# A change to a kernel

A Trainium2 kernel in raw Bass. Each change is traced through the code before it is run; then its result is given, and at the end why.

## The inputs

From the reference program:

~~~python
kernel_name = 'mk_seq_preln_d1_jaxref_r4_b1bb38'
~~~

The reference program's inputs, by name, type and shape:

~~~text
L0_attn_q_x: float32 [4, 2048, 256]
L0_attn_ln1_w: float32 [256]
L0_attn_ln1_b: float32 [256]
L0_attn_wq: float32 [256, 256]
L0_attn_bq: float32 [256]
L0_attn_wk: float32 [256, 256]
L0_attn_bk: float32 [256]
L0_attn_wv: float32 [256, 256]
L0_attn_bv: float32 [256]
L0_attn_wo: float32 [256, 256]
L0_attn_bo: float32 [256]
L0_attn_ln2_w: float32 [256]
L0_attn_ln2_b: float32 [256]
L0_attn_fc_w: float32 [256, 1024]
L0_attn_fc_b: float32 [1024]
L0_attn_proj_w: float32 [1024, 256]
L0_attn_proj_b: float32 [256]
L0_ffn_gate_w: float32 [8, 256]
L0_ffn_gate_b: float32 [8]
L0_ffn_expert_w: float32 [8, 256, 256]
L0_ffn_expert_b: float32 [8, 256]
~~~

## The kernel

This version passes the check below. Parts that the changes do not touch are left out, as marked.

~~~python
import numpy as np
from contextlib import ExitStack
import concourse.bass as bass
from concourse import mybir
BATCH, SEQ, D = 4, 2048, 256
H, HD = 16, 16
MLP = 4 * D
E = 8
TOP = 2
P = 128
NC = D // P
NM = MLP // P
T = 512
SUB = T // P
TILES = BATCH * SEQ // T
PER_BATCH = SEQ // T
RING = 4
XRING = 4
X2RING = 2
SLOTS = 4
NQ = 4
QT = T // NQ
HALF = QT // 2
TB = 4
TA = 2 * TB
GG = QT // TA
RG = 4
HG = GG // 2
ROUNDS = GG // RG
K_PARTS, Q_PARTS = (0, 1, 0), (0, 0, 1)
KP = HD * len(K_PARTS)
TERMS = tuple(zip(K_PARTS, Q_PARTS))
EPS = 1e-5
DEN_EPS = 1e-6
LAG = {"L": 0, "DS": 0, "D1": 0, "X": 0, "D2": 0, "K0": 1, "K1": 1, "VL": 1, "VT": 1, "B0": 1, "B9": 1, "Y": 2, "N": 2, "A2": 2, "R": 2,
       "H": 2, "J7": 3, "JA": 3, "XS": 4, "J2": 4, "Z": 4, "E": 4, "F1": 7, "F3": 7, "FX": 7, "XL": 8, "F2": 8}
FULL = ["L", "XS", "XL", "M1", "K0", "J2", "Y", "M2", "DS", "M3", "Z", "D1", "F2", "M4", "VL", "X", "E", "J7", "N", "D2", "K1", "A2",
        "R", "F1", "F3", "FX", "VT", "B0", "H", "B9", "JA"]
HEAD = ["L", "XS", "XL", "M1", "K0", "J2", "Y", "M2", "DS", "M3", "Z", "D1", "F2", "M4", "VL", "E", "X", "J7", "G", "N", "D2", "K1", "A2",
        "R", "F1", "F3", "FX", "VT", "B0", "H", "B9", "JA"]
def of_round(r):
    return "BC" if r[0] == "M" else r[0], int(r[1]) - 1
def rounds(name):
    out = {}
    for r in range(ROUNDS):
        c, b = {
            "pq_full0": (1, 0), "pq_free0": (1, 0), "pq_full1": (1, 0), "pq_free1": (1, 0), "rest_ready": (2, 0),
            "pt_free0": (0, r % 2 == 0), "pt_free1": (0, r % 2 == 1), "am_used": (0, 1),
            "ps_full0": (0, 2 * (r < ROUNDS - 1)), "ps_free0": (0, 2 * (r < ROUNDS - 1)),
            "ps_full1": (0, 2 * (r < ROUNDS - 1)), "ps_free1": (0, 2 * (r < ROUNDS - 1)),
            "nd_out": (0, 16 * (r == ROUNDS - 1)), "num_in": (0, 48 * (r == ROUNDS - 1)),
        }[name]
        out.update({f"B{r + 1}": int(b), f"C{r + 1}": c, f"M{r + 1}": int(b) + c})
    return out
INC = {
    "pt_full0": {"W1": 1, "WS": 1, "X": 1, "D2": 1, "VT": 1, "H": 1, "G": 1},
    "pt_free0": {"W1": 1, "WS": 1, "X": 1, "D2": 1, "VT": 1, "H": 1, "G": 1, **rounds("pt_free0")},
    "pt_full1": {"X": 1, "D2": 1, "VT": 1, "H": 1},
    "pt_free1": {"X": 1, "D2": 1, "VT": 1, "H": 1, **rounds("pt_free1")},
    "pq_full0": {"D2": 1, "F1": 1, "F3": 1, **rounds("pq_full0")},
    "pq_free0": {"D2": 1, "F1": 1, "F3": 1, **rounds("pq_free0")},
    "pq_full1": {"D2": 1, "F1": 1, "F3": 1, **rounds("pq_full1")},
    "pq_free1": {"D2": 1, "F1": 1, "F3": 1, **rounds("pq_free1")},
    "am_used": rounds("am_used"),
    "ps_full0": {"B0": 1, "B9": 1, "D2": 1, "A2": 1, "E": 1, "F2": 1, **rounds("ps_full0")},
    "ps_free0": {"B0": 1, "B9": 1, "D2": 1, "A2": 1, "E": 1, "F2": 1, **rounds("ps_free0")},
    "ps_full1": {"B0": 1, "B9": 1, "D2": 1, "A2": 1, "E": 1, "F2": 1, **rounds("ps_full1")},
    "ps_free1": {"B0": 1, "B9": 1, "D2": 1, "A2": 1, "E": 1, "F2": 1, **rounds("ps_free1")},
    "pj_full0": {"J7": 1}, "pj_free0": {"JA": 1}, "pj_full1": {"J7": 1}, "pj_free1": {"JA": 1},
    "x_in": {"L": 16},
    "x2_out": {"XS": 16}, "x2_in": {"XL": 16},
    "var_ready": {"DS": 1, "A2": 1}, "rstd_ready": {"DS": 1, "A2": 1},
    "varz_ready": {"J2": 1}, "rstdz_ready": {"J2": 1},
    "xhat_ready": {"D1": 1},
    "f_ready": {"D2": 2 * NC}, "hi_ready": {"D2": 2 * NC}, "lo_ready": {"D2": 2 * NC},
    "q_out": {"D2": 32}, "k_out": {"D2": 32}, "v_out": {"D2": 16},
    "kq_in0": {"K0": 192}, "kq_in1": {"K1": 192}, "v_in": {"VL": 32 * NQ},
    "nd_out": rounds("nd_out"), "num_in": rounds("num_in"),
    "attnT_ready": {"N": 1},
    "y_ready": {"Y": 1}, "yb_ready": {"Y": 1}, "s_ready": {"P": 1, "A2": 1},
    "h_ready": {"R": 1}, "rest_ready": rounds("rest_ready"), "h_round": {"H": NC},
    "z_ready": {"Z": 1},
    "pool_ready": {"G": 1}, "logit_ready": {"G": 1}, "gexp_ready": {"G": 1}, "gate_ready": {"G": 1},
    "acc_ready": {"P": 1, "F1": 2, "F3": 2},
    "out_stored": {"P": 16, "F2": 16},
    "dve_chain": {"N": 3, "DS": 2, "A2": 2, "J2": 2, "G": 13},
    "xw_in": {"P": 16, "FX": 32 * E}, "x_mm": {"P": 1, "FX": 2 * E}, "x_ge": {"P": 1, "FX": 2 * E},
    "x_sum": {"P": 1, "FX": 2 * E},
    "choice_ready": {"G": 1}, "chosen_in": {"P": 16, "G": 64},
    "pool_chain": {"Y": 1},
}
class Place:
    def __init__(self, stage, i, base, rates):
        self.stage, self.i, self.base, self.rates = stage, i, base, rates
        self.t = i - LAG[stage] if stage in LAG else None
    def at(self, name, more=0):
        value = self.base.get(name, 0) + more
        for index, rate in self.rates:
            if rate.get(name, 0):
                value = index * rate[name] + value
        return value
def total(stages):
    out = {}
    for name, by in INC.items():
        out[name] = sum(by.get(s, 0) for s in stages)
    return out
def plus(a, b, times=1):
    return {k: a.get(k, 0) + times * b.get(k, 0) for k in INC}
def walk(eng, run):
    base = total(["P"])
    def stages(names, i, rates):
        nonlocal base
        for s in names:
            run(Place(s, i, base, rates))
            base = plus(base, total([s]))
    def loop(lo, hi, names):
        nonlocal base
        rate = total(names)
        at = base
        with eng.Fori(0, hi - lo) as k:
            stages(names, k + lo, [(k, rate)])
        base = plus(at, rate, hi - lo)
    first = ["L", "DS", "D1", "X", "D2"]
    second = ["K0", "K1", "VL", "VT", "B0", "B9"]
    late = ["XS", "J2", "Z", "E"]
    last = ["XL", "F1", "F3", "FX", "F2"]
    def without(names, *out):
        return [s for s in names if s not in out]
    stages(["DS"], 0, [])
    stages(["L"], 1, [])
    stages(["D1", "W1", "X", "D2"], 0, [])
    stages(["DS", "D1", "VL", "K0", "K1", "X", "D2", "WS", "VT", "B0", "B9"], 1, [])
    stages([s.replace("M", "B") for s in without(FULL, "J7", "JA", *late, *last)], 2, [])
    stages(without(FULL, *late, *last), 3, [])
    loop(4, 7, without(FULL, *last))
    stages(without(HEAD, "XL", "F2"), 7, [])
    loop(8, 11, FULL)
    stages(HEAD, 11, [])
    loop(12, 15, FULL)
    stages(HEAD, 15, [])
    stages(without(FULL, *first), 16, [])
    stages(without(FULL, *first, *second), 17, [])
    stages(["XS", "XL", "C1", "J2", "C2", "Z", "C3", "F2", "C4", "J7", "E", "F1", "F3", "FX", "JA"], 18, [])
    stages(["XS", "XL", "J2", "Z", "F2", "E", "G", "F1", "F3", "FX"], 19, [])
    loop(20, 23, ["XL", "F2", "F1", "F3", "FX"])
    stages(["XL", "F2"], 23, [])
def build(nc, x, wqkv, wo, fcw, pjw, gw, ew, eb, cols, rows, ident_d, mask_d, out):
    f32 = mybir.dt.float32
    f32r = mybir.dt.float32r
    ALU = mybir.AluOpType
    ACT = mybir.ActivationFunctionType
    AX = mybir.AxisListType.X
    ctx = ExitStack()
    with ctx:
        def sb(name, shape, dt=f32):
            return ctx.enter_context(nc.sbuf_tensor(name, shape, dt))
        def sem(name):
            return ctx.enter_context(nc.semaphore(name))
        w_qkv = sb("w_qkv", [P, 3, NC, D])
        w_o = sb("w_o", [P, 2, NC, D], f32r)
        w_fc = sb("w_fc", [P, 2, NC, MLP], f32r)
        w_pj = sb("w_pj", [P, 2, NM, D], f32r)
        w_g = sb("w_g", [P, NC, E])
        w_e = sb("w_e", [P, TOP, NC, D])
        b_e = sb("b_e", [P, TOP + 1, NC])
        NCOL = 4 * NC + 3 * NC + NM
        col = sb("col", [P, NCOL])
        ln1w, ln1b, ln2w, ln2b = (col[:, NC * n:NC * (n + 1)] for n in range(4))
        b_qkv = col[:, 8:8 + 3 * NC]
        b_fc = col[:, 8 + 3 * NC:8 + 3 * NC + NM]
        row = sb("row", [P, 2 * D + 2 * E])
        ident = sb("ident", [P, P])
        mask = sb("mask", [P, P])
        mhalf = sb("mhalf", [P, 2 * SUB])
        x_sb = sb("x_sb", [P, XRING, SUB, D])
        x2_sb = sb("x2_sb", [P, X2RING, SUB, D])
        zT = sb("zT", [P, RING, NC, T])
        w_pj32 = zT[:, 0:2].rearrange("p r c t -> p (r c t)").rearrange("p (m d) -> p m d", d=D)
        w_fc32 = zT[:, 2:4].rearrange("p r c t -> p (r c t)").rearrange("p (c m) -> p c m", c=NC)
        pooled = sb("pooled", [P, NC, RING])
        mv1 = sb("mv1", [P, RING, SUB, 2])
        rs1 = sb("rs1", [P, RING, 2, SUB])
        stat = sb("stat", [P, SUB, 6])
        mv = sb("mv", [P, SUB, 2])
        var2 = sb("var2", [P, 2, SUB])
        rs = sb("rs", [P, SUB])
        mvz = sb("mvz", [P, SUB, 2])
        varz = sb("varz", [P, SUB])
        rsz = sb("rsz", [P, SUB])
        xhat = sb("xhat", [P, SUB, D])
        hn = sb("hn", [P, SUB, D])
        z = hn
        w_o32 = x2_sb[:, 0, 0:NC]
        xhT = sb("xhT", [P, NC, T])
        gelub = xhT
        hT = sb("hT", [P, 2, NC, T], f32r)
        attnT = hT
        fq = xhat[:, :, :].rearrange("p s d -> p (s d)").rearrange("p (c t) -> p c t", c=NC)
        fk = hn[:, :, :].rearrange("p s d -> p (s d)").rearrange("p (c t) -> p c t", c=NC)
        feat_v = sb("feat_v", [P, NC, T])
        out_sb = sb("out_sb", [P, SUB, D])
        acc = sb("acc", [P, NC, T])
        ge, ge3 = feat_v, xhT
        hidden = sb("hidden", [P, SLOTS, 2, T], f32r)
        kq = sb("kq", [P, 2, 2, 2 * H * HALF], f32r)
        kd, qd = kq[:, 0], kq[:, 1]
        vb = sb("vb", [P, NQ * GG, 2 * HD])
        am = sb("am", [P, 4, 512])
        expb, relub = am[:, 0:2], am[:, 2:4]
        nd = sb("nd", [P, NC + 2, T])
        ot = sb("ot", [P, H, QT])
        vd = ot
        w_x = nd[:, NC + 1].rearrange("p (c d) -> p c d", c=NC)
        num, den = nd[:, 0:NC], nd[:, NC]
        x1 = sb("x1", [P, SUB, D])
        pb128 = sb("pb128", [P, NC, P])
        den_eps = sb("den_eps", [P, 1])
        zero = sb("zero", [1, P], mybir.dt.bfloat16)
        held_at = sb("held_at", [P, 1])
        held_act = sb("held_act", [P, 2])
        g8 = sb("g8", [P, 11, E])
        LOGIT, TOP8, SHIFTED, EXP, CHOSEN, GATE, RANK, RANK8, REST, ONE = range(10)
        gs = sb("gs", [P, 4])
        gtop = sb("gtop", [P, TOP])
        choice = sb("choice", [P, 4])
        choice_i = ctx.enter_context(nc.sbuf_tensor("choice_i", [P, 4], mybir.dt.int32))
        pt = [ctx.enter_context(nc.psum_tensor(f"pt{n}", [P, 512], f32)) for n in range(2)]
        pq = [ctx.enter_context(nc.psum_tensor(f"pq{n}", [P, 512], f32)) for n in range(2)]
        ps = [ctx.enter_context(nc.psum_tensor(f"ps{n}", [P, 512], f32)) for n in range(2)]
        pj = [ctx.enter_context(nc.psum_tensor(f"pj{n}", [P, 512], f32)) for n in range(2)]
        qk_dram = [nc.dram_tensor(f"scratch_{n}", (2, 2, 2 * NQ, D, HALF), f32, kind="Internal").ap() for n in "qk"]
        x2_dram = nc.dram_tensor("scratch_x2", (TILES, P, SUB, D), f32, kind="Internal").ap()
        v_dram = nc.dram_tensor("scratch_v", (D, T), f32, kind="Internal").ap()
        nd_dram = nc.dram_tensor("scratch_nd", (NQ, 2 * HD, H, QT), f32, kind="Internal").ap()
        S = {name: sem(name) for name in INC}
        w_in = [sem(f"w_in{n}") for n in range(9)]
        fold_done = sem("fold_done")
        const_done = sem("const_done")
        x0_in = sem("x0_in")
        split_done = sem("split_done")
        x_t = x.rearrange("(n s p) d -> n p s d", s=SUB, p=P)
        out_t = out.rearrange("(n s p) d -> n p s d", s=SUB, p=P)
        block = ctx.enter_context(nc.Block())
        held = sem("held")
        def waiter(eng, own=False):
            def wait(name, value):
                if not isinstance(value, int) or value > 0:
                    eng.wait_ge(S[name], value)
                    if own and not isinstance(value, int):
                        eng.sem_inc(held, 1)
            return wait
        def qk_bank(j):
            return (ps[j], f"ps_full{j}") if j < NC else (pt[j - NC], f"pt_full{j - NC}")
        def more_chosen(eng):
            return eng.value_load(choice_i[0:1, TOP:TOP + 1], min_val=0, max_val=1)
        @block.sync
        def _(sp):
            wait = waiter(sp, own=True)
            sp.dma_start(x_sb[:, 0], x_t[0]).then_inc(x0_in, 16)
            for n, (dst, src) in enumerate([
                (ident[:, :], ident_d), (col[:, :], cols), (w_qkv[:, :, :, :], wqkv), (row[:, :], rows),
                (mask[:, :], mask_d), (w_fc32, fcw), (w_o32, wo), (w_pj32, pjw),
                (w_g[:, :, :], gw),
            ]):
                sp.dma_start(dst, src).then_inc(w_in[n], 16)
            def run(p):
                at = p.at
                if p.stage == "L":
                    for u in range(2):
                        wait(f"pj_free{u}", at(f"pj_free{u}"))
                    sp.dma_start(x_sb[:, p.t % XRING], x_t[p.t]).then_inc(S["x_in"], 16)
                if p.stage == "XS":
                    for u in range(2):
                        wait(f"pj_free{u}", at(f"pj_free{u}"))
                    sp.dma_start(x2_dram[p.t], x2_sb[:, p.t % X2RING]).then_inc(S["x2_out"], 16)
                if p.stage == "XL":
                    wait("x2_out", at("x2_out"))
                    wait("out_stored", at("out_stored"))
                    sp.dma_start(out_sb[:, :, :], x2_dram[p.t]).then_inc(S["x2_in"], 16)
                if p.stage == "D2":
                    for n, c in enumerate("qk"):
                        for m in range(NC):
                            wait("lo_ready", at("lo_ready", NC * n + m + 1))
                            sp.dma_start(qk_dram[n][p.t % 2].rearrange("w u (c p) t -> c p (w u) t", p=P)[m],
                                         hidden[:, NC * n + m].bitcast(f32).rearrange("p w (u t) -> p (w u) t", t=HALF)
                                         ).then_inc(S[f"{c}_out"], 16)
                if p.stage == "VL":
                    wait("v_out", at("v_out"))
                    wait("nd_out", at("nd_out"))
                    if isinstance(p.t, int) and p.t == 0:
                        sp.wait_ge(const_done, 4)
                    for j in range(NQ):
                        src = v_dram.rearrange("(h d) (j b t) -> j b d h t", d=HD, j=NQ, b=2)
                        for b in range(2):
                            sp.dma_start(vd[j:NQ * HD:NQ, H // 2 * b:H // 2 * (b + 1)], src[j, b]).then_inc(S["v_in"], 16)
                if p.stage in ("K0", "K1"):
                    for b in range(2):
                        wait(f"ps_full{b}", at(f"ps_full{b}"))
                    half = int(p.stage[1])
                    for c in "qk":
                        wait(f"{c}_out", at(f"{c}_out"))
                    for n, dst, parts in ((0, qd, Q_PARTS), (1, kd, K_PARTS)):
                        src = qk_dram[n][p.t % 2].rearrange("w (f g b) (d h) t -> w f b d g (h t)", f=2, g=2, h=H)
                        for f in range(2):
                            for r, w in enumerate(parts):
                                lo = 64 * f + r
                                sp.dma_start(dst[lo:lo + KP:len(parts), half].bitcast(f32).rearrange("p (g x) -> p g x", g=2),
                                             src[w, f, half]).then_inc(S[f"kq_in{half}"], 16)
                if p.stage in ("B4", "M4"):
                    wait("pt_free0", at("pt_free0"))
                    wait("pt_free1", at("pt_free1", 1))
                    sp.dma_start(nd_dram.rearrange("j e h t -> (j e) (h t)"), ot[:, :, :].rearrange("p h t -> p (h t)")
                                 ).then_inc(S["nd_out"], 16)
                    wait("attnT_ready", at("attnT_ready"))
                    wait("nd_out", at("nd_out", 16))
                    for c, dst in ((0, num[:, 0]), (1, num[:, 1]), (2, den)):
                        src = nd_dram[:, P // H * c:P // H * (c + 1)].rearrange("j e h t -> (e h) j t")
                        sp.dma_start(dst.rearrange("p (j t) -> p j t", j=NQ), src).then_inc(S["num_in"], 16)
                if p.stage == "FX":
                    wait("choice_ready", at("choice_ready"))
                    more = more_chosen(sp)
                    with sp.If(more > 0):
                        with sp.Fori(0, E) as e:
                            sp.wait_ge(S["x_sum"], at("x_sum", 2 * e))
                            sp.sem_inc(held, 1)
                            sp.dma_start(w_x, ew[:, e]).then_inc(S["xw_in"], 16)
                            sp.dma_start(b_e[:, TOP], eb[:, e]).then_inc(S["xw_in"], 16)
                    with sp.Else():
                        sp.sem_inc(S["xw_in"], 32 * E)
                if p.stage == "F2":
                    for u in range(2):
                        wait(f"ps_free{u}", at(f"ps_free{u}", 1))
                    sp.dma_start(out_t[p.t], out_sb[:, :, :]).then_inc(S["out_stored"], 16)
            walk(sp, run)
            sp.wait_ge(S["out_stored"], 16 * (TILES + 1))
        @block.gpsimd
        def _(pool):
            wait = waiter(pool)
            nc.gpsimd.memset(mhalf[:, :], -0.5).then_inc(const_done, 1)
            nc.gpsimd.memset(vd[:, :, :], 0.0).then_inc(const_done, 1)
            nc.gpsimd.memset(vb[:, :, :], 1.0).then_inc(const_done, 1)
            nc.gpsimd.memset(held_act[:, :], 0.0).then_inc(const_done, 1)
            nc.gpsimd.memset(zero[:, :], 0.0).then_inc(const_done, 1)
            for j in range(NQ):
                nc.gpsimd.memset(den_eps[32 * j:32 * (j + 1)], DEN_EPS).then_inc(const_done, 1)
                pool.wait_ge(const_done, 6 + 2 * j)
                nc.gpsimd.memset(den_eps[32 * j:32 * j + HD], 0.0).then_inc(const_done, 1)
            pool.wait_ge(const_done, 5 + 2 * NQ)
            pool.wait_ge(w_in[3], 16)
            pool.sem_inc(S["s_ready"], 1)
            pool.sem_inc(S["acc_ready"], 1)
            pool.sem_inc(S["out_stored"], 16)
            for name in ("x_mm", "x_ge", "x_sum"):
                pool.sem_inc(S[name], 1)
            pool.sem_inc(S["xw_in"], 16)
            pool.sem_inc(S["chosen_in"], 16)
            def rows_of(lo):
                return row[:, lo:lo + D].unsqueeze(1).broadcast_to([P, SUB, D])
            def run(p):
                at = p.at
                if p.stage == "DS":
                    wait("var_ready", at("var_ready", 1))
                    nc.gpsimd.tensor_tensor(rs1[:, p.t % RING], var2[:, :, :],
                                            mhalf[:, :].rearrange("p (a s) -> p a s", a=2), ALU.pow).then_inc(S["rstd_ready"], 1)
                if p.stage == "Y":
                    wait("y_ready", at("y_ready", 1))
                    nc.gpsimd.tensor_tensor(x1[:, :, :], x1[:, :, :], rows_of(0), ALU.add).then_inc(S["yb_ready"], 1)
                    slot = x_sb[:, p.t % XRING]
                    nc.gpsimd.tensor_tensor(slot, slot, rows_of(D), ALU.add).then_inc(S["pool_chain"], 1)
                if p.stage == "A2":
                    slot = x_sb[:, p.t % XRING]
                    wait("var_ready", at("var_ready", 1))
                    nc.gpsimd.tensor_tensor(rs[:, :], var2[:, 0], mhalf[:, 0:SUB], ALU.pow).then_inc(S["rstd_ready"], 1)
                    for b in range(2):
                        wait(f"ps_free{b}", at(f"ps_free{b}", 1))
                    wait("pool_chain", at("pool_chain"))
                    pool.sem_inc(held, 1)
                    nc.gpsimd.tensor_tensor(slot, slot, x1[:, :, :], ALU.add).then_inc(S["s_ready"], 1)
                if p.stage == "J2":
                    wait("varz_ready", at("varz_ready", 1))
                    nc.gpsimd.tensor_tensor(rsz[:, :], varz[:, :], mhalf[:, 0:SUB], ALU.pow).then_inc(S["rstdz_ready"], 1)
            walk(pool, run)
        @block.scalar
        def _(act):
            wait = waiter(act)
            act.wait_ge(fold_done, 1)
            act.wait_ge(const_done, 5 + 2 * NQ)
            def run(p):
                at = p.at
                if p.stage == "X":
                    wait("rest_ready", at("rest_ready"))
                    wait("acc_ready", at("acc_ready"))
                    for c in range(NC):
                        wait(f"pt_full{c}", at(f"pt_full{c}", 1))
                        nc.scalar.activation(xhT[:, c], pt[c][:, :], ACT.Identity).then_inc(S[f"pt_free{c}"], 1)
                if p.stage == "D2":
                    nc.scalar.activation(held_act[:, 1:2], held_act[:, 0:1], ACT.Exp)
                    wait("acc_ready", at("acc_ready"))
                    wait("v_out", at("v_out"))
                    for m in range(NC):
                        wait(f"pq_full{m}", at(f"pq_full{m}", 1))
                        nc.scalar.activation(feat_v[:, m], pq[m][:, :], ACT.Identity,
                                             bias=b_qkv[:, 2 * NC + m:2 * NC + m + 1]).then_inc(S[f"pq_free{m}"], 1)
                    wait("v_in", at("v_in"))
                    for m in range(NC):
                        wait(f"pq_free{m}", at(f"pq_free{m}", 1))
                    act.dma_start(v_dram.rearrange("(c p) t -> p c t", p=P), feat_v[:, :, :]).then_inc(S["v_out"], 16)
                    wait("am_used", at("am_used"))
                    def rounded(j):
                        wait("f_ready", at("f_ready", j + 1))
                        src = (fq, fk)[j // NC][:, j % NC]
                        nc.scalar.activation(hidden[:, j, 0], src, ACT.Identity).then_inc(S["hi_ready"], 1)
                    for j in range(2 * NC):
                        bank, full = qk_bank(j)
                        wait(full, at(full, 1))
                        wait("f_ready", at("f_ready", max(j - 1, 0)))
                        nc.scalar.activation(expb[:, j % 2], bank[:, :], ACT.Exp, bias=b_qkv[:, j:j + 1])
                        nc.scalar.activation(relub[:, j % 2], bank[:, :], ACT.Relu,
                                             bias=b_qkv[:, j:j + 1]).then_inc(S[full.replace("full", "free")], 1)
                        if j:
                            rounded(j - 1)
                    rounded(2 * NC - 1)
                if p.stage == "VT":
                    for u in range(2):
                        wait(f"pt_full{u}", at(f"pt_full{u}", 1))
                        src = pt[u][:, :].rearrange("p (g d j) -> p j g d", d=HD, j=NQ)
                        dst = vb[:, :, :].rearrange("p (j g) e -> p j g e", j=NQ)[:, :, GG // 2 * u:GG // 2 * (u + 1), 0:HD]
                        nc.scalar.activation(dst, src, ACT.Identity).then_inc(S[f"pt_free{u}"], 1)
                if p.stage == "H":
                    for c in range(NC):
                        wait(f"pt_full{c}", at(f"pt_full{c}", 1))
                        nc.scalar.activation(hT[:, 0, c], pt[c][:, :], ACT.Identity).then_inc(S["h_round"], 1)
                if p.stage[0] in "BCM" and p.stage not in ("B0", "B9"):
                    parts, r = of_round(p.stage)
                    for u in range(2):
                        if "C" in parts:
                            m = 2 * r + u
                            wait(f"pq_full{u}", at(f"pq_full{u}", 1))
                            if m == 0:
                                wait("acc_ready", at("acc_ready"))
                                wait("q_out", at("q_out"))
                                wait("k_out", at("k_out"))
                            wait("rest_ready", at("rest_ready", u - 1 if r else 0))
                            nc.scalar.activation(gelub[:, u], pq[u][:, :], ACT.Gelu, bias=b_fc[:, m:m + 1])
                            nc.scalar.activation(hidden[:, m % SLOTS, 0], pq[u][:, :], ACT.Gelu,
                                                 bias=b_fc[:, m:m + 1]).then_inc(S[f"pq_free{u}"], 1)
                        if "B" in parts and u == 0:
                            wait("am_used", at("am_used", 1))
                            dst = ot[:, :, :].rearrange("p h (b a g) -> p b g h a", b=2, g=HG)
                            src = pt[r % 2][:, :].rearrange("p (g h a) -> p g h a", g=RG, h=H)
                            nc.scalar.activation(dst[:, r // 2, RG * (r % 2):RG * (r % 2 + 1)], src, ACT.Identity,
                                                 bias=den_eps[:, :]).then_inc(S[f"pt_free{r % 2}"], 1)
                if p.stage == "E":
                    for c in range(NC):
                        wait(f"ps_full{c}", at(f"ps_full{c}", 1))
                        nc.scalar.activation(zT[:, p.t % RING, c], ps[c][:, :], ACT.Identity,
                                             accum_out=pooled[:, c, bass.ds(p.t % RING, 1)]).then_inc(S[f"ps_free{c}"], 1)
                if p.stage == "G":
                    wait("logit_ready", at("logit_ready", 1))
                    nc.scalar.activation(g8[:, EXP], g8[:, SHIFTED], ACT.Exp).then_inc(S["gexp_ready"], 1)
                    wait("acc_ready", at("acc_ready"))
                    wait("x_sum", at("x_sum"))
                    wait("choice_ready", at("choice_ready", 1))
                    act.sem_inc(held, 1)
                    for n in range(TOP):
                        e = act.value_load(choice_i[0:1, n:n + 1], min_val=0, max_val=E - 1)
                        act.dma_start(w_e[:, n], ew[:, e]).then_inc(S["chosen_in"], 16)
                        act.dma_start(b_e[:, n], eb[:, e]).then_inc(S["chosen_in"], 16)
                if p.stage in ("F1", "F3"):
                    if p.stage == "F3":
                        nc.scalar.activation(held_act[:, 1:2], held_act[:, 0:1], ACT.Gelu)
                    e = 0 if p.stage == "F1" else 1
                    if e == 0:
                        wait("v_out", at("v_out"))
                    wait("chosen_in", at("chosen_in"))
                    wait("acc_ready", at("acc_ready"))
                    for m in range(NC):
                        wait(f"pq_full{m}", at(f"pq_full{m}", 1))
                        nc.scalar.activation((ge, ge3)[e][:, m], pq[m][:, :], ACT.Gelu,
                                             bias=b_e[:, e, m:m + 1]).then_inc(S[f"pq_free{m}"], 1)
                if p.stage == "FX":
                    more = more_chosen(act)
                    with act.If(more > 0):
                        wait("acc_ready", at("acc_ready"))
                        wait("v_out", at("v_out"))
                        with act.Fori(0, E) as e:
                            for m in range(NC):
                                act.wait_ge(S["x_mm"], at("x_mm", 2 * e + m + 1))
                                nc.scalar.activation(ge[:, m], pq[m][:, :], ACT.Gelu,
                                                     bias=b_e[:, TOP, m:m + 1]).then_inc(S["x_ge"], 1)
                    with act.Else():
                        act.sem_inc(S["x_ge"], 2 * E)
            walk(act, run)
        @block.vector
        def _(dve):
            wait = waiter(dve)
            def run(p):
                at = p.at
                links = [0]
                def link(ins):
                    links[0] += 1
                    ins.then_inc(S["dve_chain"], 1)
                    wait("dve_chain", at("dve_chain", links[0]))
                def transposed():
                    wait("pt_full0", at("pt_full0"))
                    wait("pt_full1", at("pt_full1"))
                def hold():
                    nc.vector.memset(held_at[:, :], 0.0)
                def stats(src, into):
                    hold()
                    for s in range(SUB):
                        last = nc.vector.bn_stats(stat[:, s], src[:, s])
                    link(last)
                    hold()
                    for s in range(SUB):
                        last = nc.vector.bn_aggr(into[:, s], stat[:, s])
                    link(last)
                def normed(dst, src, mean, rstd):
                    for s in range(SUB):
                        last = nc.vector.tensor_scalar(dst[:, s], src[:, s], mean(s), rstd(s), ALU.subtract, ALU.mult)
                    return last
                if p.stage in ("DS", "D1", "Y"):
                    slot = p.t % XRING
                    m1 = mv1[:, p.t % RING]
                    r1 = rs1[:, p.t % RING]
                if p.stage == "DS":
                    if isinstance(p.t, int) and p.t == 0:
                        dve.wait_ge(x0_in, 16)
                    wait("x_in", at("x_in"))
                    stats(x_sb[:, slot], mv)
                    nc.vector.tensor_copy(m1, mv[:, :, :])
                    nc.vector.tensor_scalar(var2[:, 0], mv[:, :, 1], 1.0 + EPS, EPS * EPS, ALU.mult, ALU.add)
                    nc.vector.tensor_scalar(var2[:, 1], mv[:, :, 1], EPS, None, ALU.add).then_inc(S["var_ready"], 1)
                if p.stage == "D1":
                    wait("rstd_ready", at("rstd_ready"))
                    transposed()
                    wait("lo_ready", at("lo_ready"))
                    normed(xhat, x_sb[:, slot], lambda s: m1[:, s, 0:1], lambda s: r1[:, 0, s:s + 1]).then_inc(S["xhat_ready"], 1)
                if p.stage == "W1":
                    dve.wait_ge(w_in[1], 16)
                    dve.wait_ge(const_done, 4)
                    wait("pt_full0", at("pt_full0", 1))
                    nc.vector.tensor_tensor(b_qkv, b_qkv, pt[0][:, 0:3 * NC], ALU.add).then_inc(S["pt_free0"], 1)
                    for n in range(3):
                        for c in range(NC):
                            last = nc.vector.tensor_scalar(w_qkv[:, n, c], w_qkv[:, n, c], ln1w[:, c:c + 1], None, ALU.mult)
                    last.then_inc(fold_done, 1)
                if p.stage == "WS":
                    wait("pt_full0", at("pt_full0", 1))
                    nc.vector.tensor_tensor(b_fc, b_fc, pt[0][:, 0:NM], ALU.add).then_inc(S["pt_free0"], 1)
                    for c in range(NC):
                        last = nc.vector.tensor_scalar(w_fc32[:, c], w_fc32[:, c], ln2w[:, c:c + 1], None, ALU.mult)
                    last.then_inc(fold_done, 1)
                    dve.wait_ge(fold_done, 2)
                    dve.wait_ge(w_in[3], 16)
                    dve.wait_ge(w_in[4], 16)
                    dve.wait_ge(w_in[6], 16)
                    dve.wait_ge(w_in[7], 16)
                    for n, (w, w32) in enumerate(((w_o, w_o32), (w_fc, w_fc32), (w_pj, w_pj32))):
                        nc.vector.tensor_copy(w[:, 0], w32).then_inc(split_done, 1)
                        dve.wait_ge(split_done, 2 * n + 1)
                        nc.vector.tensor_tensor(w[:, 1], w32, w[:, 0].bitcast(f32), ALU.subtract).then_inc(split_done, 1)
                if p.stage == "D2":
                    def rest(j):
                        wait("hi_ready", at("hi_ready", j + 1))
                        src = (fq, fk)[j // NC][:, j % NC]
                        nc.vector.tensor_tensor(hidden[:, j, 1], src, hidden[:, j, 0].bitcast(f32),
                                                ALU.subtract).then_inc(S["lo_ready"], 1)
                    for j in range(2 * NC):
                        _, full = qk_bank(j)
                        free = full.replace("full", "free")
                        wait(free, at(free, 1))
                        nc.vector.scalar_tensor_tensor((fq, fk)[j // NC][:, j % NC], expb[:, j % 2], 1.0, relub[:, j % 2],
                                                       ALU.min, ALU.add).then_inc(S["f_ready"], 1)
                        if j:
                            rest(j - 1)
                    rest(2 * NC - 1)
                def masked(h, k):
                    for b in range(2):
                        wait(f"ps_full{b}", at(f"ps_full{b}", k))
                        nc.vector.tensor_tensor(am[:, 2 * b + h].rearrange("p (g n) -> p g n", n=P),
                                                ps[b][:, :].rearrange("p (g n) -> p g n", n=P),
                                                mask[:, :].unsqueeze(1).broadcast_to([P, RG, P]),
                                                ALU.mult).then_inc(S[f"ps_free{b}"], 1)
                if p.stage == "B0":
                    wait("f_ready", at("f_ready"))
                    masked(0, 1)
                elif p.stage == "B9":
                    masked(1, 1)
                elif p.stage[0] in "BCM":
                    parts, r = of_round(p.stage)
                    for u in range(2):
                        if "C" in parts:
                            m = 2 * r + u
                            wait(f"pq_free{u}", at(f"pq_free{u}", 1))
                            nc.vector.tensor_tensor(hidden[:, m % SLOTS, 1], gelub[:, u], hidden[:, m % SLOTS, 0].bitcast(f32),
                                                    ALU.subtract).then_inc(S["rest_ready"], 1)
                        if "B" in parts and r < ROUNDS - 1:
                            masked(u, u + 1)
                if p.stage == "H":
                    for c in range(NC):
                        wait("h_round", at("h_round", c + 1))
                        nc.vector.tensor_tensor(hT[:, 1, c], pt[c][:, :], hT[:, 0, c].bitcast(f32),
                                                ALU.subtract).then_inc(S[f"pt_free{c}"], 1)
                if p.stage == "N":
                    wait("num_in", at("num_in"))
                    link(nc.vector.reciprocal(den, den))
                    link(nc.vector.tensor_tensor(num, num, den.unsqueeze(1).broadcast_to([P, NC, T]), ALU.mult))
                    link(nc.vector.tensor_copy(attnT[:, 0], num))
# ... lines 610 to 714 left out
        def _(pe):
# ... lines 716 to 718 left out
            def run(p):
                at = p.at
                def bank_q(n, k):
                    wait(f"pq_free{n}", at(f"pq_free{n}", k))
                def transposed(bank, src, c):
                    for s in range(SUB):
                        last = nc.tensor.transpose(bank[:, P * s:P * (s + 1)], src[:, s, P * c:P * (c + 1)], ident[:, :])
                    return last
                def transposes(src):
                    for c in range(NC):
                        wait(f"pt_free{c}", at(f"pt_free{c}"))
                        transposed(pt[c], src, c).then_inc(S[f"pt_full{c}"], 1)
                def expert(w, m):
                    for c in range(NC):
                        last = nc.tensor.matmul(pq[m][:, :], w[:, c, P * m:P * (m + 1)], zT[:, p.t % RING, c],
                                                start=(c == 0), stop=(c == NC - 1))
                    return last
                def copied(k):
                    for c in range(2):
                        wait(f"pt_free{c}", at(f"pt_free{c}", k))
# ... lines 739 to 767 left out
                if p.stage == "VT":
                    wait("v_in", at("v_in"))
                    rows, n = vd[0:NQ * HD].rearrange("p h t -> p (h t)"), NQ * HD
                    for u in range(2):
                        wait(f"pt_free{u}", at(f"pt_free{u}"))
# ... lines 773 to 777 left out
                def scores(r, h):
                    def group(src, j, g):
                        lo = P * HG * (j % 2)
                        return src[64 * (j // 2):64 * (j // 2) + KP, r // 2, lo + RG * (r % 2) + g:lo + P * HG:HG]
                    for g in range(RG):
                        for j in (h, h + 2):
                            last = nc.tensor.matmul(ps[j // 2][:, P * g:P * (g + 1)], group(kd, j, g), group(qd, j, g),
                                                    start=True, stop=True)
                            if g == RG - 1:
                                last.then_inc(S[f"ps_full{j // 2}"], 1)
                def weighted(r):
                    for g in range(RG):
                        for j in range(NQ):
                            last = nc.tensor.matmul(pt[r % 2][32 * j:32 * j + 32, P * g:P * (g + 1)], vb[:, GG * j + RG * r + g],
                                                    am[:, j, P * g:P * (g + 1)], start=True, stop=True)
                    last.then_inc(S["am_used"], 1)
# ... lines 794 to 807 left out
                def up(m):
                    bank_q(m % 2, 0)
                    if m == 0:
                        wait("h_round", at("h_round"))
                        copied(0)
                    order = [(a, b, c) for a, cb in ((0, (0, 1)), (1, (0,))) for c in range(NC) for b in cb]
                    for n, (a, b, c) in enumerate(order):
                        last = nc.tensor.matmul(pq[m % 2][:, :], w_fc[:, b, c, P * m:P * (m + 1)], hT[:, a, c],
                                                start=(n == 0), stop=(n == len(order) - 1))
                    last.then_inc(S[f"pq_full{m % 2}"], 1)
# ... lines 818 to 904 left out
def kernel(**inputs):
# ... lines 906 to 908 left out
    def chunks(w):
        return np.moveaxis(w.reshape(-1, P, *w.shape[1:]), 1, 0)
    def heads_inner(w):
        return np.swapaxes(w.reshape(*w.shape[:-1], H, HD), -1, -2).reshape(w.shape)
    arrays = {
        "x": get["attn_q_x"].reshape(BATCH * SEQ, D),
        "wqkv": np.stack([chunks(heads_inner(get["attn_wq"])), chunks(heads_inner(get["attn_wk"])), chunks(get["attn_wv"])], 1),
        "wo": chunks(get["attn_wo"].reshape(H, HD, D).transpose(1, 0, 2).reshape(D, D)),
        "fcw": chunks(get["attn_fc_w"]),
        "pjw": chunks(get["attn_proj_w"]),
# ... lines 919 to 923 left out
        "rows": np.tile(np.concatenate([get["attn_bo"], get["attn_proj_b"], get["ffn_gate_b"],
# ... lines 925 to 930 left out
    for name, a in arrays.items():
        a = np.ascontiguousarray(a)
        maps[f"in_{name}"] = a
        args.append(nc.dram_tensor(f"in_{name}", a.shape, mybir.dt.from_np(a.dtype), kind="ExternalInput").ap())
    out = nc.dram_tensor("out", (BATCH * SEQ, D), mybir.dt.float32, kind="ExternalOutput").ap()
# ... lines 936 to 939 left out
~~~

## The check

Each version is built for the chip and then run in the instruction-level simulator with its race detector on. The run must end, and the outputs must be finite and agree with the reference within bounds. A version can fail by a data race, a semaphore race, a deadlock, NaN or inf, wrong values, a read of memory that it has not written, or a refusal by the build. The simulator fills memory that was never written with NaN and refuses most reads of bytes that still belong to an earlier tile. The race detector takes semaphore waits and drains, with what follows from them, as order. Queue order serves between TensorE's matmuls and transposes, except in the row-tile case below; on another engine it does not order a compute instruction's write after an earlier compute instruction's read, whatever the distance. It also counts as data races, when nothing orders them, two engines on one PSUM bank and 32-partition quadrant, reads included; two matmuls from different row tiles of one tiling mode into one bank and quadrant; and two Pool instructions in which different Q7 cores both read or both write the same 16 partitions, the cores being counted from each operand's start partition. A wait on an engine's compute instruction covers its earlier compute instructions. Most reads of SBUF or PSUM bytes last written under another tensor's name are refused, padding included.

## Change 1, to the kernel above

~~~diff
--- before.py
+++ after.py
@@ -230,7 +230,7 @@
         pj = [ctx.enter_context(nc.psum_tensor(f"pj{n}", [P, 512], f32)) for n in range(2)]
         qk_dram = [nc.dram_tensor(f"scratch_{n}", (2, 2, 2 * NQ, D, HALF), f32, kind="Internal").ap() for n in "qk"]
         x2_dram = nc.dram_tensor("scratch_x2", (TILES, P, SUB, D), f32, kind="Internal").ap()
-        v_dram = nc.dram_tensor("scratch_v", (D, T), f32, kind="Internal").ap()
+        v_dram = nc.dram_tensor("scratch_v", (2, D, T), f32, kind="Internal").ap()
         nd_dram = nc.dram_tensor("scratch_nd", (NQ, 2 * HD, H, QT), f32, kind="Internal").ap()
         S = {name: sem(name) for name in INC}
         w_in = [sem(f"w_in{n}") for n in range(9)]
@@ -290,7 +290,7 @@
                     if isinstance(p.t, int) and p.t == 0:
                         sp.wait_ge(const_done, 4)
                     for j in range(NQ):
-                        src = v_dram.rearrange("(h d) (j b t) -> j b d h t", d=HD, j=NQ, b=2)
+                        src = v_dram[p.t % 2].rearrange("(h d) (j b t) -> j b d h t", d=HD, j=NQ, b=2)
                         for b in range(2):
                             sp.dma_start(vd[j:NQ * HD:NQ, H // 2 * b:H // 2 * (b + 1)], src[j, b]).then_inc(S["v_in"], 16)
                 if p.stage in ("K0", "K1"):
@@ -401,10 +401,9 @@
                         wait(f"pq_full{m}", at(f"pq_full{m}", 1))
                         nc.scalar.activation(feat_v[:, m], pq[m][:, :], ACT.Identity,
                                              bias=b_qkv[:, 2 * NC + m:2 * NC + m + 1]).then_inc(S[f"pq_free{m}"], 1)
-                    wait("v_in", at("v_in"))
                     for m in range(NC):
                         wait(f"pq_free{m}", at(f"pq_free{m}", 1))
-                    act.dma_start(v_dram.rearrange("(c p) t -> p c t", p=P), feat_v[:, :, :]).then_inc(S["v_out"], 16)
+                    act.dma_start(v_dram[p.t % 2].rearrange("(c p) t -> p c t", p=P), feat_v[:, :, :]).then_inc(S["v_out"], 16)
                     wait("am_used", at("am_used"))
                     def rounded(j):
                         wait("f_ready", at("f_ready", j + 1))
~~~

### Trace

1. Hunks in order.
 - `v_dram` grows from (D, T) to (2, D, T), internal DRAM.
 - SP, `VL`: the source becomes `v_dram[p.t % 2]`. The eight DMAs and their `v_in` increments stay.
 - ACT, `D2`: `wait("v_in", ...)` goes, and the store targets `v_dram[p.t % 2]`. The `pq_free` waits and the `v_out` increment stay.

2. Shapes and indices. `v_dram[p.t % 2]` is (256, 512). The load's "(h d) (j b t)" gives h=16, d=16, j=4, b=2, t=64, and `src[j, b]` is d, h, t as before. The store gives p=128, c=2, t=512, matching `feat_v`. In loops p.t is an expression: k+3 for `VL` and k+4 for `D2` in `loop(4, 7)`, never negative. SP already indexes `qk_dram[n][p.t % 2]`, also with lag 1 in `K0`, and ACT already indexes `zT[:, p.t % RING, c]` and issues `ew[:, e]` DMAs with a register index. No operand form is new in kind. SBUF does not change.

3. Does each load read the slot stored for it? `D2` has lag 0 and `VL` lag 1. Trip 0: `D2` stores t=0 in slot 0. Trip 1: `VL` t=0 reads slot 0, then `D2` t=1 stores slot 1. Trip 2: `VL` t=1 reads slot 1, `D2` t=2 stores slot 0. Trip 9: `VL` t=8 reads slot 0, `D2` t=9 stores slot 1. Trip 16: `VL` t=15 reads slot 1, with no `D2`. `VL` precedes `D2` in `FULL`, so `wait("v_out", at("v_out"))` counts stores 0..i-1: 16 at trip 1, 32 at trip 2, 256 at trip 16. The full count has landed before each load, and every slot is written before its first read.

4. Can `D2` of trip i overwrite slot i%2 while `VL` of t=i-2 still reads it? That load ran in trip i-1. For i=2: the load of t=0 raises `v_in` to 128; PE in `VT` of trip 1 has `wait("v_in", at("v_in"))`, which is 128 there. Its transposes then raise `pt_full0` and `pt_full1` (increment lines left out; the stage table gives one each). ACT's `VT` waits `pt_full{u}` at +1 and precedes trip 2's `D2`. All trips 1 to 15 contain `VT` after `D2`, so the chain holds with the last store at i=15 too. Store against store two trips back: ACT waits `v_out` for all earlier stores at the top of `D2`.

5. Could load t=i-1 now overlap store t=i? Yes, and this is the intended overlap; they touch different slots.

6. What else hung on the removed wait? First `vd`, which is `ot`. ACT writes `ot` in rounds B1..B4 of the next trip. `VT` on ACT comes earlier and waits for PE, which waited `v_in` and read `vd`. The wait for `nd_out` ahead of the `VL` writes stays on SP.

7. Second, `hidden`. ACT's `D2` writes `hidden[:, j, 0]`, which the q and k DMAs of t=i-1 read. From trip 2, SP's `K0` waits `q_out` and `k_out` before it issues `VL`, so `v_in` used to imply them. From trip 3, ACT waits `q_out` and `k_out` itself at C1, m == 0. Trip 2 has only B rounds. There SP's B4 issues the `num_in` DMAs after `K0`; DVE's `N` waits `num_in` before its `D2`; and `rounded` waits `f_ready` from that `D2`. The order survives. In trip 1 `VL` is issued before `K0`, so `v_in` never implied `q_out`; whatever orders that reuse is unaffected.

8. `feat_v`: its writes wait `v_out`, unchanged, and `F1` and `FX` wait `v_out` too. `am` is guarded by `am_used`.

9. Could `v_in` now be met by another trip's increments? `VL` at trip i+1 waits `v_out` of `D2` at trip i+1-1 = i. For PE's wait in `VT` of trip i, the next increments come from `VL` of trip i+1, which needs only the trip-i store. That store does not follow the trip-i `VT`. The next `VL`, however, also waits `nd_out` for trip i+1's B4. B4 follows `pt_free0`, `pt_free1` of rounds that ACT runs after its trip-i `VT`, so PE has passed its wait. The trip 1 to 2 step has B rounds as well; so does every later one up to 16.

10. Deadlock: a wait was removed and no increment changed, so no cycle can appear.

11. Forecast: a pass. The riskiest access is the store into slot i%2 against the load two tiles back, closed by PE's `wait("v_in", at("v_in"))` in `VT` and ACT's `wait(f"pt_full{u}", at(f"pt_full{u}", 1))`. The remaining risk lies in left-out PE lines.

Verdict before the run: it passes the check (chance of passing: 88 in 100).

### Result

The version failed with a data race.

~~~text
RaceCondition: Single-core race (core 0)
WRITE(hidden) without proper synchronization with prior op READ(hidden) that updates q_out to 16, but this WRITE only waited on q_out >= 0. The prior op is SDMA packets on HWDGE queue of SP (qSPDynamicHW) engines 0,1,2,3,4,5,6,7,8,9,10,11,12,13,14,15 (#11 on engine 0).
Prior Instruction I-64 :  SP DMACopy wait:S[lo_ready]>=1 out=[dt.float32@scratch_q_set:[[64, 128], [16384, 16], [1, 64]]] in=[dt.float32@hidden_set:[[4096, 128], [64, 16], [1, 64]]] queue=qSPDynamicHW mode=Copy oob_is_err=True cce_op=AluOpType.bypass single_packet=False ant_dge_precooked=True  update:S[q_out]+=16
Current Instruction I-2051 : ACT Activation wait:S[f_ready]>=5 out=[dt.float32r@hidden_set:[[4096, 128], [1, 512]]] in=[dt.float32@xhat_set:[[1024, 128], [1, 512]], 0, 1, 0] func=ActivationFunctionType.Identity  update:S[hi_ready]++1
~~~

## Trying a fix

Step 7 reached this reuse and dismissed it wrongly for trip 1. I-64 is the t=0 q DMA reading `hidden`; I-2051, `f_ready` at 5, is `rounded(0)` of t=1, holding only `q_out` >= 0. `VL` is issued after that DMA on SP's queue, over all 16 engines. Within one ring a later packet's write comes after an earlier packet's read, so the removed ACT wait for `v_in` did cover the q and k reads, although `K0` comes after `VL`. `f_ready` says nothing of them, and the `q_out` and `k_out` waits at C1 start in trip 3. The k DMAs, reading slots 2 and 3, are exposed alike. A repair must put both completions ahead of ACT's first `hidden` write in `D2`. Waiting there, just before `rounded`, also covers DVE's low parts through `hi_ready`, and keeps the `v_dram` overlap.

~~~diff
--- before.py
+++ after.py
@@ -406,4 +406,6 @@
                     act.dma_start(v_dram[p.t % 2].rearrange("(c p) t -> p c t", p=P), feat_v[:, :, :]).then_inc(S["v_out"], 16)
                     wait("am_used", at("am_used"))
+                    wait("q_out", at("q_out"))
+                    wait("k_out", at("k_out"))
                     def rounded(j):
                         wait("f_ready", at("f_ready", j + 1))
~~~

In trip 1 both waits ask for 32, the full t=0 count, and at t=0 they vanish. The next `q_out` and `k_out` increments need `lo_ready`, hence `hi_ready` raised after these waits, so neither a semaphore race nor a cycle appears. `x2_sb` reads by `XS` stay covered through `num_in`, which DVE awaits in `N`. What remains is some other read that `v_in` covered by ring order, reused in left-out lines; that risk looks small. Chance of passing: 86 in 100.

The patched version passed the check.

The run confirms that the added waits remove the race and that no second fault shows in the simulator; the patched version was not run on a chip. It cures the fault and keeps the `v_dram` overlap. ACT now waits for `k_out` before `rounded(0)`, though slots 2 and 3 need it only from `rounded(2)`; no run tested either wait alone. So the repair did not have to put both completions ahead of the first `hidden` write; the old wait for `v_in` also ordered the reads, but restoring it would take back the overlap. That `XS` reads stay covered rests on left-out `x2_sb` writes.

## Why change 1 failed

The Trainium skill's page on DMA bandwidth and descriptors gives the deciding rule: within one queue of one SDMA engine, a later descriptor's completion guarantees that an earlier one has finished reading. Before the change, ACT's `wait("v_in", at("v_in"))` stood for 128 in trip 1 and so protected `hidden`. On a chip nothing holds ACT back either, so a late read could store tile 1's values as tile 0's; not run.

The trace in hindsight. Step 7 went wrong. It says that in trip 1 "`VL` is issued before `K0`, so `v_in` never implied `q_out`; whatever orders that reuse is unaffected". It looked only for an SP wait on `q_out` ahead of `VL`, and then assumed some other order without naming it.

The printed code showed it: the stage list for trip 1 begins `"DS", "D1", "VL", "K0", "K1", "X", "D2"`, with no B or C round before `D2`, so ACT's own `q_out` wait at `m == 0` and the `num_in` chain are both absent. Listing ACT's waits in trip 1 before `rounded(0)` leaves `acc_ready`, `v_out`, bank semaphores and `f_ready` (`rest_ready` and `am_used` are still at 0 and wait for nothing), none of which follows the q and k stores. For the bank semaphores this rests on left-out PE lines, and the race report bears it out. Step 11 then placed the risk in `v_dram` and in left-out PE lines, though the printed lines already showed no wait that takes the place of `v_in` for `hidden` in trip 1. Steps 3 and 4 on the `v_dram` slots hold.

To carry over. When a wait on a DMA's semaphore is removed, list also the earlier DMAs on the same queue and engines whose source reads it covered. For each buffer they read, name the wait that now precedes the next overwrite, beginning with the first trip that reuses it.
